# A change to a kernel

A Trainium2 kernel in raw Bass. Each change is traced through the code before it is run; then its result is given, and at the end why.

## The inputs

The reference program's inputs, by name, type and shape:

~~~text
x: float32 [32, 128, 256]
ctx_1024: float32 [32, 128, 256]
condB_tau: float32 [32]
fside_BxS2_0: float32 [32, 128]
condB_pt: float32 [32]
_lenS2: int32 [32]
L0_xcond_Wq: float32 [256, 256]
L0_xcond_bq: float32 [256]
L0_xcond_Wk: float32 [256, 256]
L0_xcond_bk: float32 [256]
L0_xcond_Wv: float32 [256, 256]
L0_xcond_bv: float32 [256]
L0_xcond_Wo: float32 [256, 256]
L0_xcond_bo: float32 [256]
L0_ffn_gate: float32 [256, 8]
L0_ffn_W1: float32 [8, 256, 1024]
L0_ffn_b1: float32 [8, 1024]
L0_ffn_W2: float32 [8, 1024, 256]
L0_ffn_b2: float32 [8, 256]
L0_ffn_Ws1: float32 [256, 1024]
L0_ffn_bs1: float32 [1024]
L0_ffn_Ws2: float32 [1024, 256]
L0_ffn_bs2: float32 [256]
L1_xcond_Wq: float32 [256, 256]
L1_xcond_bq: float32 [256]
L1_xcond_Wk: float32 [256, 256]
L1_xcond_bk: float32 [256]
L1_xcond_Wv: float32 [256, 256]
L1_xcond_bv: float32 [256]
L1_xcond_Wo: float32 [256, 256]
L1_xcond_bo: float32 [256]
L1_ffn_w_gate: float32 [1024, 256]
L1_ffn_w_up: float32 [1024, 256]
L1_ffn_w_down: float32 [256, 1024]
L2_xcond_W_a: float32 [256, 256]
L2_xcond_W_c: float32 [256, 512]
L2_ffn_bn_gamma: float32 [256]
L2_ffn_bn_beta: float32 [256]
L2_ffn_w_q: float32 [2048, 256]
L2_ffn_keys_p: float32 [8, 64, 2, 128]
L2_ffn_down: float32 [16384, 256]
L2_ffn_up: float32 [16384, 256]
L3_xcond_Wq: float32 [256, 256]
L3_xcond_bq: float32 [256]
L3_xcond_Wk: float32 [256, 256]
L3_xcond_bk: float32 [256]
L3_xcond_Wv: float32 [256, 256]
L3_xcond_bv: float32 [256]
L3_xcond_Wo: float32 [256, 256]
L3_xcond_bo: float32 [256]
L3_ffn_gate_w: float32 [8, 256]
L3_ffn_expert_w: float32 [8, 256, 256]
~~~

## The kernel

This version passes the check below. Parts that the changes do not touch are left out, as marked.

~~~python
from contextlib import ExitStack
import concourse.bass as bass
from concourse import mybir
ALU = mybir.AluOpType
ACT = mybir.ActivationFunctionType
F32 = mybir.dt.float32
BF16 = mybir.dt.bfloat16
F16 = mybir.dt.float16
I32 = mybir.dt.int32
U32 = mybir.dt.uint32
AX_X = mybir.AxisListType.X
P = 128
TILES = 32
D = 256
KC = D // P
# ... lines 16 to 18 left out
G = 4
GT = G * P
GROUPS = TILES // G
LN_EPS = 1e-5
class Tally:
    def __init__(self, sem, turn, per):
        self.sem, self.base, self.per, self.n = sem, turn * per, per, 0
# ... lines 26 to 28 left out
    def wait(self, eng):
        eng.wait_ge(self.sem, self.base + self.n)
    def close(self):
# ... lines 32 to 44 stand in the diff
    def wait(self, eng):
        eng.wait_ge(self.loaded, 16 * len(self.sources))
    def free(self):
        self.stack.close()
class Ring:
    def __init__(self, name, sem, banks, uses):
        assert len(uses) % len(banks) == 0
        self.banks, self.uses = banks, uses
        self.n_banks, self.per = len(banks), len(uses)
        self.full = sem(name + "_full")
        self.taken = [sem(f"{name}_taken{b}") for b in range(len(banks))]
        self.at = {u: n for n, u in enumerate(uses)}
    def bank(self, use):
        return self.banks[self.at[use] % self.n_banks]
    def start_empty(self, eng):
        for s in self.taken:
            eng.sem_inc(s, 1)
    def skip(self, eng, use):
        eng.sem_inc(self.full, 1)
        eng.sem_inc(self.taken[self.at[use] % self.n_banks], 1)
# ... lines 65 to 67 left out
    def wait_full(self, eng, turn, use):
        eng.wait_ge(self.full, turn * self.per + self.at[use] + 1)
# ... lines 70 to 73 left out
    def wait_taken(self, eng, turn, use):
        n = self.at[use]
        eng.wait_ge(self.taken[n % self.n_banks], turn * (self.per // self.n_banks) + n // self.n_banks + 2)
# ... lines 77 to 84 left out
def finish_rows(dve, keep, link, t, bst):
    link.wait(dve)
    link.inc(dve.bn_stats(bst[:, :], keep["X"][:, t, :]))
    link.wait(dve)
    link.inc(dve.bn_aggr(keep["MV"][:, t, :], bst[:, :]))
def groups(eng, group):
    for g in range(GROUPS):
# ... lines 92 to 98 stand in the diff
        def sem(name):
            return keep["semaphore"](f"{tag}_{name}")
        def bank(name):
            return ctx.enter_context(nc.psum_tensor(f"{tag}_ps_{name}", [P, 512], F32))
        X, MV, ident, marks = keep["X"], keep["MV"], keep["ident"], keep["marks"]
        wq, wk, wv, wo, bq, bk, bv, bo = (w.at[n] for n in ("wq", "wk", "wv", "wo", "bq", "bk", "bv", "bo"))
        rstd = sb("rstd", [P, TILES])
        nmr = sb("nmr", [P, TILES])
        bq4 = sb("bq4", [P, 2, KC])
        ones_h = sb("ones_h", [P, P], BF16)
# ... lines 109 to 117 stand in the diff
        xn = sb("xn", [P, G, D])
        xnT = sb("xnT", [P, KC, GT])
        kraw = sb("kraw", [P, 2, GT])
        qT = sb("qT", [P, 2, 2, KC, GT])
        kT = sb("kT", [P, 2, KC, GT])
# ... lines 123 to 126 left out
        rden = sb("rden", [P, D])
        oT = sb("oT", [P, 2, KC, P])
# ... lines 129 to 134 stand in the diff
        ps_m = bank("m")
        s_banks = [ps_s[:, r, :, :].rearrange("p c n -> p (c n)") for r in range(4)]
        ctx_loaded = [sem(f"ctx_loaded{s}") for s in range(2)]
        rstd_sq, rstd_ready, norm_ready = sem("rstd_sq"), sem("rstd_ready"), sem("norm_ready")
        bias_ready, bvw_ready, zero_ready = sem("bias_ready"), sem("bvw_ready"), sem("zero_ready")
        bo_full, bo_taken = sem("bo_full"), sem("bo_taken")
# ... lines 141 to 145 left out
        s_full, max_ready, p_ready = sem("s_full"), sem("max_ready"), sem("p_ready")
        t_full, t_taken = sem("t_full"), sem("t_taken")
# ... lines 148 to 153 stand in the diff
        def _(sp):
            def load(g):
                s = g % 2
# ... lines 157 to 166 stand in the diff
                sp.wait_ge(k_ready, KC * (g - 2) + KC)
                sp.wait_ge(delta_ready, g - 1)
                load(g)
        @block.scalar
        def _(act):
            def keys(g, c, src):
                n = g * KC + c
                act.wait_ge(k_full, n + 1)
# ... lines 175 to 181 stand in the diff
                                         scale=rstd[:, t:t + 1], bias=nmr[:, t:t + 1])
                ins.then_inc(xn_ready, 1)
# ... lines 184 to 187 left out
            def queries(g, s, c, src):
                act.wait_ge(q_full, g * KC + c + 1)
                for e in range(2):
                    ins = act.activation(qT[:, s, e, c, :], src, ACT.Identity, scale=marks[:, e:e + 1],
                                         bias=bq4[:, e, c:c + 1])
                ins.then_inc(q_taken, 1)
            def values(g, s, n, src):
                act.wait_ge(v_full, g * 2 + n + 1)
                pairs = v[:, s, n * HEADS:(n + 1) * HEADS, :].rearrange("p a (b e) -> p a b e", b=3)
                act.activation(pairs[:, :, 0:3:2, :], src.rearrange("p (a b e) -> p a b e", b=2, e=DK),
                               ACT.Copy).then_inc(v_taken, 1)
# ... lines 199 to 202 left out
            def outputs(t, parity):
# ... lines 204 to 206 left out
                act.activation(y[:, parity, :], ps_m[:, 0:D], ACT.Copy).then_inc(y_taken, 1)
            def group(g, s):
                more = not is_last(g)
                m = ps_m[:, :]
                for u in range(G):
# ... lines 212 to 230 left out
                        queries(g + 1, 1 - s, u - 1, m)
                    if more and u == 3:
# ... lines 233 to 257 stand in the diff
        @block.gpsimd
        def _(pool):
            def split(g, s):
# ... lines 261 to 267 stand in the diff
                    link.inc(pool.tensor_tensor(piece[:, 2 + n, :], piece[:, n, :],
                                                marks[:, 2 + n:3 + n].broadcast_to([P, GT]), ALU.mult))
                    pool.wait_ge(link.sem, link.base + link.n)
                    ins = pool.tensor_tensor(rest[:, :] if n == 0 else delta3[:, s, :], part, piece[:, 2 + n, :], ALU.add)
# ... lines 272 to 276 left out
            def keys(g, s, c):
                pool.wait_ge(k_taken, g * KC + c + 1)
                pool.tensor_tensor(kT[:, s, c, :], kraw[:, c % 2, :], tau[:, s, :], ALU.mult).then_inc(k_ready, 1)
            def rows(t, parity):
# ... lines 281 to 283 left out
                pool.tensor_tensor(tmp[:, parity:parity + 1, :], x,
                                   bo2[:, :].rearrange("p (a n) -> p a n", a=1), ALU.add).then_inc(tmp_ready, 1)
                pool.wait_ge(tmp_ready, t + 1)
                pool.wait_ge(y_taken, t + 1)
                pool.tensor_tensor(x, y[:, parity, :].rearrange("p (a n) -> p a n", a=1),
                                   tmp[:, parity:parity + 1, :], ALU.add).then_inc(x_ready, 1)
            def group(g, s):
                more = not is_last(g)
                for u in range(G):
# ... lines 293 to 295 left out
                    if not at_start(t, 2):
                        rows(t - 2, u % 2)
                    if more and u == 0:
                        split(g + 1, 1 - s)
            if integers:
                integers.constants(pool)
            split(0, 0)
            for c in range(KC):
                keys(0, 0, c)
            pool.wait_ge(bo_taken, 1)
            groups(pool, group)
            for t in (TILES - 2, TILES - 1):
                rows(t, t % 2)
        @block.tensor
# ... lines 310 to 316 stand in the diff
                ins.then_inc(k_full, 1)
            def columns(g, n, dst):
                pe.wait_ge(xn_ready, g + 1)
                for u in (2 * n, 2 * n + 1):
                    for k in range(KC):
                        at = k * 256 + (u % 2) * P
                        ins = pe.transpose(dst[:, at:at + P], xn[:, u, k * P:(k + 1) * P], ident[:, :])
# ... lines 324 to 330 left out
            def values(s, n, dst):
                for u in range(2):
                    at = (2 * n + u) * P
                    for k in range(KC):
                        ins = pe.matmul(dst[:, u * D:(u + 1) * D], ctx_t[:, s, k, at:at + P], wv[:, k, :],
                                        start=(k == 0), stop=(k == KC - 1))
                ins.then_inc(v_full, 1)
# ... lines 338 to 418 left out
            def group(g, s):
                more = not is_last(g)
                m = ps_m[:, :]
                for u in range(G):
# ... lines 423 to 430 left out
                    if not at_start(t, 2):
# ... lines 432 to 437 left out
                        if integers and t == TOTALS_AT + 1:
                            pe.wait_ge(integers.mean_link, 1)
# ... lines 440 to 450 left out
                    if integers and t == TOTALS_AT:
                        after_second_filler(g, u)
                        integers.totals(pe, ps_m[:, D:D + 3])
# ... lines 454 to 456 left out
            pe.wait_ge(bvw_ready, 2)
# ... lines 458 to 472 stand in the diff
                output_rows(t, t % 2)
        @block.vector
        def _(dve):
# ... lines 476 to 488 left out
            def divide(t, parity):
                dve.wait_ge(o_full, t + 1)
                dve.reciprocal(rden[:, :], ps_o[:, D:2 * D]).then_inc(den_ready, 1)
# ... lines 492 to 501 left out
            def group(g, s):
                for u in range(G):
# ... lines 504 to 508 left out
                    if integers and t == TOTALS_AT:
# ... lines 510 to 534 stand in the diff
            for t in (TILES - 2, TILES - 1):
# ... lines 536 to 540 left out
class BitWeights:
    names = ("gate", "up", "down")
    def __init__(self, nc, keep, w):
        self.stack = ExitStack()
        self.w = w
        self.raw = [w.at[n] for n in self.names]
        def sb(name, shape, dt=F32):
            return self.stack.enter_context(nc.sbuf_tensor(f"bq_{name}", shape, dt, side="right"))
# ... lines 549 to 555 left out
        self.consts, self.sums_ready, self.summed = (
            keep["semaphore"]("bq_consts"), keep["semaphore"]("bq_sums_ready"), keep["semaphore"]("bq_summed"))
        self.mean_link, self.scales_ready = keep["semaphore"]("bq_mean_link"), keep["semaphore"]("bq_scales_ready")
        self.shifted, self.whole, self.clipped = (
            keep["semaphore"]("bq_shifted"), keep["semaphore"]("bq_whole"), keep["semaphore"]("bq_clipped"))
# ... lines 561 to 577 left out
    def scales(self, dve, src):
# ... lines 579 to 583 left out
        dve.reciprocal(self.wscale[:, :], self.wmean[:, 0:3]).then_inc(self.scales_ready, 1)
    def rounded(self, act, i):
        n, q = i // 8, i % 4
        at = slice(q * 512, (q + 1) * 512)
        r = self.raw[n][:, at]
        if i % 8 < 4:
            act.wait_ge(self.scales_ready, 1)
            act.activation(r, r, ACT.Identity, scale=self.wscale[:, n:n + 1], bias=self.shift[:, 0:1]).then_inc(
# ... lines 592 to 600 left out
    def free(self):
        self.stack.close()
TOKENS = TILES * P
EXPERTS = 8
CAPACITY = TOKENS // EXPERTS
SLOTS = CAPACITY // P
# ... lines 607 to 616 left out
def shared_ffn(nc, keep, w, probs, idx, row_dram, sum_dram, load_held, following):
    tag = "sh"
    ROUNDS = 15
    ET = EXPERTS * TILES
    PIECE = TILES // 2
    PIECES = 2 * EXPERTS
    with ExitStack() as ctx:
        def sb(name, shape, dt=F32):
            return ctx.enter_context(nc.sbuf_tensor(f"{tag}_{name}", shape, dt))
        def sem(name):
            return keep["semaphore"](f"{tag}_{name}")
        X, MV, ident = keep["X"], keep["MV"], keep["ident"]
        w1, w2, gate, b1, b2 = (w.at[n] for n in ("w1", "w2", "gate", "b1", "b2"))
        rstd = sb("rstd", [P, TILES])
# ... lines 631 to 639 left out
        before = sb("before", [P, P])
# ... lines 641 to 644 left out
        part = sb("part", [P, 1])
# ... lines 646 to 667 left out
        hi = sb("hi", [P, ET])
        lo = sb("lo", [P, ET], BF16)
# ... lines 670 to 674 left out
        banks = [ctx.enter_context(nc.psum_tensor(f"{tag}_ps{b}", [P, 512], F32)) for b in range(8)]
# ... lines 676 to 682 left out
        rstd_sq, rstd_done = sem("rstd_sq"), sem("rstd_done")
# ... lines 684 to 692 left out
        sum_v = sum_dram.rearrange("(t p) n -> p t n", p=P)
        block = ctx.enter_context(nc.Block())
# ... lines 695 to 718 left out
        def _(pool):
            pool.memset(ones[:, :], 1.0).then_inc(pool_link, 1)
            pool.memset(carry[:, :], 1.0).then_inc(pool_link, 1)
            pool.wait_ge(pool_link, 2)
            pool.affine_select(out=before[:, :], in_=ones[:, :], compare_op=ALU.is_gt, fill=0.0, base=0,
                               pattern=[[1, P]], channel_multiplier=-1).then_inc(consts, 1)
            pool.memset(carry[:, :].rearrange("p (e t) -> p e t", e=EXPERTS)[:, :, 0:1], 0.0).then_inc(consts, 1)
            pool.iota(iota_i[:, :], [[1, P]], base=0, channel_multiplier=0).then_inc(pool_link, 1)
            pool.iota(part_i[:, :], [[0, 1]], base=0, channel_multiplier=1).then_inc(pool_link, 1)
            pool.iota(tile_i[:, :], [[0, EXPERTS], [1, TILES]], base=0, channel_multiplier=0).then_inc(pool_link, 1)
            pool.wait_ge(pool_link, 5)
            pool.tensor_copy(iota[:, :], iota_i[:, :]).then_inc(consts, 1)
            pool.tensor_copy(iota_b[:, :], iota_i[:, :]).then_inc(consts, 1)
            pool.tensor_copy(part[:, :], part_i[:, :]).then_inc(consts, 1)
            pool.tensor_copy(tile_f[:, :], tile_i[:, :]).then_inc(consts, 1)
# ... lines 734 to 837 left out
            def norm(g):
                if g >= 2:
                    dve.wait_ge(row_stored[g % 2], g // 2 * 16)
                    first.wait_full(dve, g - 2, "xt1")
                for u in range(G):
                    t = g * G + u
                    dve.tensor_scalar(row[:, g % 2, u, :], X[:, t, :], MV[:, t, 0:1], rstd[:, t:t + 1], ALU.subtract,
                                      ALU.mult).then_inc(xn_ready, 1)
# ... lines 846 to 995 left out
def load_expert(sp, w, held, s, e):
    one = slice(e, e + 1)
    for name, src in (("w1", w["W1"].rearrange("e (k p) n -> p e k n", p=P)[:, one, :, :]),
                      ("w2", w["W2"].rearrange("e (k p) n -> p e k n", p=P)[:, one, :, :]),
# ... lines 1000 to 1006 stand in the diff
            return ctx.enter_context(nc.sbuf_tensor(f"{tag}_{name}", shape, dt))
        def sem(name):
            return keep["semaphore"](f"{tag}_{name}")
        X, MV, ident = keep["X"], keep["MV"], keep["ident"]
        w1, w2, b1, b2, w_loaded = held["w1"], held["w2"], held["b1"], held["b2"], held["loaded"]
        row = sb("row", [P, 2, SLOTS, ROW])
        score = sb("score", [P, 2, SLOTS])
# ... lines 1014 to 1045 stand in the diff
                pool.tensor_copy(tok[:, s:s + 1, :], idx[:, slice(e, e + 1), :]).then_inc(tok_ready, 1)
                pool.wait_ge(tok_ready, e + 1)
                for c in range(SLOTS):
                    pool.indirect_dma_start(out=row[:, s, c, :], out_offset=None, in_=row_dram[:, :],
                                            in_offset=bass.IndirectOffsetOnAxis(ap=tok[:, s, c:c + 1], axis=0),
                                            ).then_inc(gathered[s], 16)
            gather(0, 0)
            def turn(i, last):
                for s in range(2):
                    e = i * 2 + s
                    if not (last and s == 1):
                        gather(1 - s, e + 1)
                    pool.wait_ge(y_ready, e + 2)
                    for c in range(SLOTS):
# ... lines 1060 to 1067 stand in the diff
        def _(act):
            def columns(e):
# ... lines 1070 to 1074 left out
            def turn(i, last):
                for s in range(2):
                    e = i * 2 + s
                    act.wait_ge(w_loaded[s], i * 64 + 64)
                    for c in range(HCH):
                        main.wait_full(act, e, f"up{c}")
                        main.take(act.activation(hT[:, c, :], main.bank(f"up{c}")[:, :], ACT.Gelu_apprx_tanh,
                                                 bias=b1[:, s, c:c + 1]), f"up{c}")
# ... lines 1083 to 1127 left out
        def _(dve):
            dve.sem_inc(scores_out, 1)
            dve.sem_inc(y_ready, 1)
            dve.sem_inc(y_stored, 2)
            for i in range(0, EXPERTS // 2):
                for s in range(2):
                    e = i * 2 + s
                    dve.wait_ge(gathered[s], (i + 1) * 16 * SLOTS)
# ... lines 1136 to 1139 left out
                    dve.wait_ge(y_stored, e + 1)
                    for u in range(SLOTS):
                        main.wait_full(dve, e, f"y{u}")
                        main.take(dve.tensor_tensor(tmp[:, u, :], main.bank(f"y{u}")[:, 0:D], b2[:, s, :], ALU.add),
                                  f"y{u}")
                    dve.wait_ge(scores_out, e + 2)
                    for u in range(SLOTS):
# ... lines 1147 to 1160 stand in the diff
        def sb(name, shape, dt=F32):
            return ctx.enter_context(nc.sbuf_tensor(f"{tag}_{name}", shape, dt))
        def sem(name):
            return keep["semaphore"](f"{tag}_{name}")
        X, MV, ident = keep["X"], keep["MV"], keep["ident"]
        wmean = integers.wmean
# ... lines 1167 to 1170 left out
        rstd = sb("rstd", [P, TILES])
        nmr = sb("nmr", [P, TILES])
# ... lines 1173 to 1181 left out
        bst = sb("bst", [P, 6])
        banks = [ctx.enter_context(nc.psum_tensor(f"{tag}_ps{b}", [P, 512], F32)) for b in range(8)]
# ... lines 1184 to 1187 left out
        rstd_sq, setup = sem("rstd_sq"), sem("setup")
# ... lines 1189 to 1191 left out
        block = ctx.enter_context(nc.Block())
        @block.sync
        def _(sp):
            following.load(sp)
        @block.scalar
        def _(act):
            def norm(t):
                act.activation(xn[:, t % 2, :], X[:, t, :], ACT.Identity, scale=rstd[:, t:t + 1],
                               bias=nmr[:, t:t + 1]).then_inc(xn_ready, 1)
# ... lines 1201 to 1210 left out
            def h_rounded(t):
                act.wait_ge(asc_ready, t + 1)
                act.activation(hr[:, :], h[:, t % 2, :], ACT.Identity, scale=asc[:, t % 2, 1:2],
                               bias=shift[:, 0:1]).then_inc(hr_ready, 1)
# ... lines 1215 to 1365 left out
def windowed_attention(nc, keep, w, ctxT, following):
    tag = "wa"
    with ExitStack() as ctx:
        def sb(name, shape, dt=F32):
            return ctx.enter_context(nc.sbuf_tensor(f"{tag}_{name}", shape, dt))
        def sem(name):
            return keep["semaphore"](f"{tag}_{name}")
        X, MV, ident = keep["X"], keep["MV"], keep["ident"]
        waT, wc, pt, len_i = (w.at[n] for n in ("waT", "wc", "pt", "len"))
        first_key = sb("first_key", [P, TILES])
        last = sb("last", [P, TILES])
# ... lines 1377 to 1379 left out
        rstd = sb("rstd", [P, TILES])
        ctx_t = sb("ctx_t", [P, 2, KC, GT])
# ... lines 1382 to 1394 left out
        bst = sb("bst", [P, 6])
        banks = [ctx.enter_context(nc.psum_tensor(f"{tag}_ps{b}", [P, 512], F32)) for b in range(8)]
# ... lines 1397 to 1400 left out
        ctx_loaded = [sem(f"ctx_loaded{s}") for s in range(2)]
        pool_link, consts, rstd_sq, setup = sem("pool_link"), sem("consts"), sem("rstd_sq"), sem("setup")
# ... lines 1403 to 1406 left out
        block = ctx.enter_context(nc.Block())
        @block.sync
        def _(sp):
            for g in range(2):
                sp.dma_start(ctx_t[:, g, :, :], ctxT_v[:, :, g * GT:(g + 1) * GT]).then_inc(ctx_loaded[g], 16)
            following.load(sp)
            for g in range(2, GROUPS):
                cp.wait_full(sp, g - 2, "v1")
                sp.dma_start(ctx_t[:, g % 2, :, :], ctxT_v[:, :, g * GT:(g + 1) * GT]).then_inc(ctx_loaded[g % 2], 16)
        @block.gpsimd
        def _(pool):
            pool.iota(iota_i[:, :], [[1, P]], base=0, channel_multiplier=0).then_inc(pool_link, 1)
            pool.wait_ge(pool_link, 1)
            pool.tensor_copy(iota[:, :], iota_i[:, :]).then_inc(consts, 1)
# ... lines 1421 to 1561 left out
            def norm(g):
                if g >= 1:
                    xt.wait_full(dve, g - 1, "xt1")
                for u in range(G):
                    t = g * G + u
                    dve.tensor_scalar(xn[:, u:u + 1, :], X[:, t:t + 1, :], MV[:, t, 0:1],
                                      rstd[:, t:t + 1], ALU.subtract, ALU.mult).then_inc(xn_ready, 1)
# ... lines 1569 to 1646 left out
ECH = PK_EXPERTS // P
PICKS = PK_HEADS * PK_TOP
TB = 16
TP = TB // 2
# ... lines 1651 to 1653 left out
PAIRS = TILES // 2
UNITS = ECH // 2
def product_key_experts(nc, keep, w, experts_w, x_dram):
    tag = "pk"
    with ExitStack() as ctx:
        def sb(name, shape, dt=F32):
            return ctx.enter_context(nc.sbuf_tensor(f"{tag}_{name}", shape, dt))
        def sem(name):
            return keep["semaphore"](f"{tag}_{name}")
        X, MV, ident = keep["X"], keep["MV"], keep["ident"]
# ... lines 1664 to 1667 left out
        rstd = sb("rstd", [P, TILES])
# ... lines 1669 to 1693 left out
        rows = sb("rows", [P, 4, PICKS], F16)
# ... lines 1695 to 1703 left out
        bst = sb("bst", [P, 6])
# ... lines 1705 to 1717 left out
        rstd_sq, setup, xn_ready, stats = sem("rstd_sq"), sem("setup"), sem("xn_ready"), sem("stats")
# ... lines 1719 to 1732 left out
        block = ctx.enter_context(nc.Block())
        @block.sync
        def _(sp):
            for g in range(GROUPS):
                at = slice(g * G * D, (g + 1) * G * D)
                sp.dma_start(x_dram[:, at], X[:, g * G:(g + 1) * G, :].rearrange("p a n -> p (a n)")).then_inc(
                    x_stored[g], 16)
                if g == 1:
                    for dst, src in ((wq, w["wq"]), (keys, w["keys"]), (gamma[:, :], w["gamma"]),
                                     (beta[:, :], w["beta"])):
                        sp.dma_start(dst, src).then_inc(w_loaded, 16)
            for t in range(TILES):
                if t % G == 0:
                    sp.wait_ge(x_stored[t // G], 16)
                if t >= 2:
                    tail.wait_taken(sp, t - 2, "y")
                sp.dma_start(xo[:, t % 2, :], x_dram[:, t * D:(t + 1) * D]).then_inc(xo_loaded[t % 2], 16)
# ... lines 1750 to 1776 left out
            def norm(t):
                for k in range(KC):
                    ins = act.activation(xb[:, t % 2, k, :], XT[:, t // 2, k, t % 2 * P:(t % 2 + 1) * P], ACT.Identity,
                                         scale=bn[:, k, 0:1], bias=bn[:, k, 1:2])
                ins.then_inc(xb_ready, 1)
# ... lines 1782 to 1920 left out
            def norm(g):
                for u in range(G):
                    t = g * G + u
                    if g:
                        xt.wait_full(dve, g - 1, f"xt{u // 2}")
                    dve.tensor_scalar(xn[:, u, :], X[:, t, :], MV[:, t, 0:1], rstd[:, t:t + 1], ALU.subtract,
                                      ALU.mult).then_inc(xn_ready, 1)
# ... lines 1928 to 2080 left out
MOE = 8
def top2_experts(nc, keep, w, out):
    tag = "mo"
    with ExitStack() as ctx:
        def sb(name, shape, dt=F32):
            return ctx.enter_context(nc.sbuf_tensor(f"{tag}_{name}", shape, dt))
        def sem(name):
            return keep["semaphore"](f"{tag}_{name}")
        X, MV, ident = keep["X"], keep["MV"], keep["ident"]
# ... lines 2090 to 2092 left out
        rstd = sb("rstd", [P, TILES])
# ... lines 2094 to 2105 left out
        banks = [ctx.enter_context(nc.psum_tensor(f"{tag}_ps{b}", [P, 512], F32)) for b in range(8)]
# ... lines 2107 to 2110 left out
        rstd_sq = sem("rstd_sq")
# ... lines 2112 to 2120 left out
        block = ctx.enter_context(nc.Block())
        @block.sync
        def _(sp):
            for g in range(0, GROUPS):
                sp.wait_ge(acc_ready, g + 1)
                sp.dma_start(out_v[:, bass.ds(g * G, G), :], acc[:, 1, :, :]).then_inc(stored, 16)
            sp.wait_ge(stored, 16 * (GROUPS + 1))
        @block.gpsimd
        def _(pool):
            pool.iota(iota_i[:, :], [[1, MOE]], base=0, channel_multiplier=0).then_inc(pool_link, 1)
            pool.wait_ge(pool_link, 1)
            pool.tensor_copy(iota[:, :], iota_i[:, :]).then_inc(consts, 1)
# ... lines 2133 to 2191 left out
        def _(dve):
# ... lines 2193 to 2195 left out
            def norm(g):
                if not (isinstance(g, int) and g == 0):
                    first.wait_full(dve, g - 1, "xt1")
                for u in range(G):
                    t = g * G + u
                    dve.tensor_scalar(xn[:, u:u + 1, :], X[:, t:t + 1, :], MV[:, t, 0:1],
                                      rstd[:, t:t + 1], ALU.subtract, ALU.mult).then_inc(xn_ready, 1)
            def weights(g, s):
# ... lines 2204 to 2229 left out
                shape = [P, G, MOE]
# ... lines 2231 to 2241 left out
            def turn(g, s, more):
# ... lines 2243 to 2264 left out
                dve.sem_inc(acc_ready, 1)
# ... lines 2266 to 2269 left out
def build(nc, a, out):
    with ExitStack() as ctx:
        def sb(name, shape, dt=F32):
            return ctx.enter_context(nc.sbuf_tensor(name, shape, dt))
        keep = {"X": sb("X", [P, TILES, D]), "MV": sb("MV", [P, TILES, 2]), "ident": sb("ident", [P, P]),
                "eps": sb("eps", [P, 1]), "marks": sb("marks", [P, 4]), "tau": a["tau"], "delta": a["delta"]}
        X, MV, ident = keep["X"], keep["MV"], keep["ident"]
        in_use = []
        def semaphore(name):
            in_use.append(nc.alloc_semaphore(name))
            return in_use[-1]
        def clear_semaphores():
            nc.clear_and_free_semaphores(in_use)
            nc.all_engine_barrier()
            in_use.clear()
        keep["semaphore"] = semaphore
        def chunked(v):
            return v.rearrange("(k p) n -> p k n", p=P)
        def attention_weights(n):
            w = {k: a[f"L{n}_{k}"] for k in ("wq", "wk", "wv", "wo", "bq", "bk", "bv", "bo")}
            return Ahead(nc, f"a{n}", "left", [
# ... lines 2291 to 2313 stand in the diff
                pool.memset(keep["eps"][:, :], LN_EPS)
# ... lines 2315 to 2339 stand in the diff
            expert_w = {k: a[f"L0_{k}"] for k in ("W1", "W2", "b1", "b2")}
            held = {n: c2.enter_context(nc.sbuf_tensor(f"ro_{n}", shape, F32)) for n, shape in (
                ("w1", [P, 2, KC, HID]), ("w2", [P, 2, HCH, D]), ("b1", [P, 2, HCH]), ("b2", [P, 2, D]))}
            held["loaded"] = [semaphore(f"ro_w_loaded{s}") for s in range(2)]
            def load_held(sp, s):
# ... lines 2345 to 2357 stand in the diff
            ("pt", [P, TILES], F32, a["L2_pt"]), ("len", [P, TILES], I32, a["L2_len"])])
# ... lines 2359 to 2364 stand in the diff
        windowed_attention(nc, keep, win_w, a["ctxT"], experts_w)
        win_w.free()
        clear_semaphores()
# ... lines 2368 to 2370 left out
            "beta": a["L2_beta"]}, experts_w, x_dram)
        experts_w.free()
# ... lines 2373 to 2379 stand in the diff
    import numpy as np
    def rows(v):
# ... lines 2382 to 2384 left out
    a = {"x": np.asarray(i["x"]), "ctxT": turned(np.asarray(i["ctx_1024"]).reshape(TILES * P, D))}
# ... lines 2386 to 2433 left out
~~~

## The check

Each version is built for the chip and then run in the instruction-level simulator with its race detector on. The run must end, and the outputs must be finite and agree with the reference within bounds. A version can fail by a data race, a semaphore race, a deadlock, NaN or inf, wrong values, a read of memory that it has not written, or a refusal by the build. The simulator fills memory that was never written with NaN and refuses most reads of bytes that still belong to an earlier tile.

## Change 1, to the kernel above

~~~diff
--- before.py
+++ after.py
@@ -32,13 +32,18 @@
         assert self.n == self.per, (self.sem, self.n, self.per)
 class Ahead:
     def __init__(self, nc, tag, side, parts):
-        self.stack = ExitStack()
+        self.stack, self.nc, self.tag, self.side = ExitStack(), nc, tag, side
         self.loaded = nc.alloc_semaphore(f"{tag}_w_loaded")
         self.at, self.sources = {}, []
         for name, shape, dt, source in parts:
-            t = self.stack.enter_context(nc.sbuf_tensor(f"{tag}_{name}", shape, dt, side=side))
-            self.at[name] = t
-            self.sources.append((t[tuple(slice(None) for _ in shape)], source))
+            t = self.room(name, shape, dt)
+            self.add(t[tuple(slice(None) for _ in shape)], source)
+    def room(self, name, shape, dt=F32):
+        self.at[name] = self.stack.enter_context(
+            self.nc.sbuf_tensor(f"{self.tag}_{name}", shape, dt, side=self.side))
+        return self.at[name]
+    def add(self, dst, source):
+        self.sources.append((dst, source))
     def load(self, sp):
         for dst, src in self.sources:
             sp.dma_start(dst, src).then_inc(self.loaded, 16)
@@ -92,7 +97,14 @@
         group(g, g % 2)
 def is_last(g):
     return isinstance(g, int) and g == GROUPS - 1
-def attention(nc, keep, tag, w, ctxT, following, load_first=False, integers=None):
+class Arrival:
+    PARTS = ((0, G), (G, 4 * G), (4 * G, TILES))
+    LATE = 2 * G
+    def __init__(self, sems, load=None, x_first=False):
+        self.sems, self.load, self.x_first = sems, load, x_first
+    def wait(self, eng, t):
+        eng.wait_ge(self.sems[t // (TILES // 4)], 16)
+def attention(nc, keep, tag, w, inputs, ctxT, following, load_first=False, integers=None, arrival=None):
     with ExitStack() as ctx:
         def sb(name, shape, dt=F32):
             return ctx.enter_context(nc.sbuf_tensor(f"{tag}_{name}", shape, dt))
@@ -109,9 +121,7 @@
         bvw = sb("bvw", [P, KC, P])
         bo2 = sb("bo2", [P, D])
         ones = sb("ones", [P, 3 * DK])
-        ctx_t = sb("ctx_t", [P, 2, KC, GT])
-        tau = sb("tau", [P, 2, GT])
-        delta = sb("delta", [P, 2, GT])
+        ctx_t, tau, delta = (inputs.at[n] for n in ("ctx_t", "tau", "delta"))
         piece = sb("piece", [P, 4, GT], BF16)
         rest = sb("rest", [P, GT])
         delta3 = sb("delta3", [P, 2, GT], BF16)
@@ -129,6 +139,7 @@
         y = sb("y", [P, 2, D])
         tmp = sb("tmp", [P, 2, D])
         bst = sb("bst", [P, 6])
+        first_bst = sb("first_bst", [P, TILES, 6])
         ps_s = ctx.enter_context(nc.psum_tensor(f"{tag}_ps_s", [P, 4, 4, P], F32))
         ps_t = [bank(f"t{n}") for n in range(2)]
         ps_o = bank("o")
@@ -148,6 +159,15 @@
         o_full, den_ready, o_taken = sem("o_full"), sem("den_ready"), sem("o_taken")
         y_full, y_taken, tmp_ready, x_ready = sem("y_full"), sem("y_taken"), sem("tmp_ready"), sem("x_ready")
         row_link = sem("row_link")
+        stats_link, stats_ready = sem("stats_link"), sem("stats_ready")
+        parts = Arrival.PARTS if arrival else ((0, TILES),)
+        def part_of(g):
+            return [lo <= g * G < hi for lo, hi in parts].index(True)
+        def wait_context(eng, g, s):
+            if g == 0:
+                inputs.wait(eng)
+            else:
+                eng.wait_ge(ctx_loaded[s], (g - s) * 24 + 48 * s)
         ctx_v = ctxT.rearrange("(k p) n -> p k n", p=P)
         block = ctx.enter_context(nc.Block())
         @block.sync
@@ -157,10 +177,12 @@
                 sp.dma_start(ctx_t[:, s, :, :], ctx_v[:, :, g * GT:(g + 1) * GT]).then_inc(ctx_loaded[s], 16)
                 sp.dma_start(tau[:, s, :], keep["tau"][:, g * GT:(g + 1) * GT]).then_inc(ctx_loaded[s], 16)
                 sp.dma_start(delta[:, s, :], keep["delta"][:, g * GT:(g + 1) * GT]).then_inc(ctx_loaded[s], 16)
-            load(0)
             if load_first:
+                inputs.load(sp)
                 w.load(sp)
             load(1)
+            if arrival and arrival.load:
+                arrival.load(sp)
             following.load(sp)
             for g in range(2, GROUPS):
                 sp.wait_ge(v_full, 2 * (g - 2) + 2)
@@ -175,7 +197,13 @@
                 if not at_start(n, 2):
                     act.wait_ge(k_ready, n - 1)
                 act.activation(kraw[:, c % 2, :], src, ACT.Identity, bias=bk[:, c:c + 1]).then_inc(k_taken, 1)
+            def deviations(n):
+                lo, hi = parts[n]
+                if arrival:
+                    act.wait_ge(stats_ready, n + 1)
+                act.activation(rstd[:, lo:hi], MV[:, lo:hi, 1], ACT.Sqrt, bias=keep["eps"][:, 0:1]).then_inc(rstd_sq, 1)
             def norm(g):
+                act.wait_ge(norm_ready, part_of(g) + 1)
                 for u in range(G):
                     t = g * G + u
                     ins = act.activation(xn[:, u:u + 1, :], X[:, t:t + 1, :], ACT.Identity,
@@ -233,25 +261,28 @@
                         values(g + 1, 1 - s, 1, m)
                         if g + 2 < GROUPS:
                             norm(g + 2)
+                    if arrival and t == Arrival.LATE:
+                        deviations(2)
                     if integers and g == 3 and u < 3:
                         integers.magnitudes(act, u)
                     if integers and 0 <= t - ROUND_FROM < 12:
                         integers.rounded(act, 2 * (t - ROUND_FROM))
                         integers.rounded(act, 2 * (t - ROUND_FROM) + 1)
-            act.activation(rstd[:, :], MV[:, :, 1], ACT.Sqrt, bias=keep["eps"][:, 0:1]).then_inc(rstd_sq, 1)
+            deviations(0)
+            norm(0)
             w.wait(act)
             for c in range(KC):
                 keys(0, c, s_banks[c])
-            act.wait_ge(norm_ready, 1)
-            norm(0)
-            values(0, 0, 0, ps_o[:, :])
-            values(0, 0, 1, ps_m[:, :])
             for n in range(2):
                 columns(0, n, ps_t[n][:, :])
             act.wait_ge(bias_ready, 1)
             for c in range(KC):
                 queries(0, 0, c, s_banks[2 + c])
+            if arrival:
+                deviations(1)
             norm(1)
+            values(0, 0, 0, ps_o[:, :])
+            values(0, 0, 1, ps_m[:, :])
             groups(act, group)
             for t in (TILES - 2, TILES - 1):
                 outputs(t, t % 2)
@@ -261,7 +292,7 @@
                 link = Tally(delta_link, g, 5)
                 if not at_start(g, 1):
                     pool.wait_ge(delta_ready, g)
-                pool.wait_ge(ctx_loaded[s], (g - s) * 24 + 48)
+                wait_context(pool, g, s)
                 for n, part in enumerate((delta[:, s, :], rest[:, :])):
                     link.inc(pool.tensor_copy(piece[:, n, :], part))
                     pool.wait_ge(link.sem, link.base + link.n)
@@ -310,7 +341,7 @@
         def _(pe):
             def keys(g, s, c, dst):
                 if c == 0:
-                    pe.wait_ge(ctx_loaded[s], (g - s) * 24 + 48)
+                    wait_context(pe, g, s)
                 for k in range(KC):
                     ins = pe.matmul(dst, wk[:, k, c * P:(c + 1) * P], ctx_t[:, s, k, :], start=(k == 0),
                                     stop=(k == KC - 1))
@@ -458,15 +489,15 @@
             for k in range(KC):
                 ins = pe.matmul(ps_m[:, 0:D], bvw[:, k, :], wo[:, k, :], start=(k == 0), stop=(k == KC - 1))
             ins.then_inc(bo_full, 1)
-            values(0, 0, ps_o[:, :])
-            pe.wait_ge(bo_taken, 1)
-            values(0, 1, ps_m[:, :])
             for n in range(2):
                 columns(0, n, ps_t[n][:, :])
             for c in range(KC):
                 queries(0, c, s_banks[2 + c])
             pe.wait_ge(zero_ready, 4)
             scores(0, 0, 0)
+            values(0, 0, ps_o[:, :])
+            pe.wait_ge(bo_taken, 1)
+            values(0, 1, ps_m[:, :])
             groups(pe, group)
             for t in (TILES - 2, TILES - 1):
                 pe.wait_ge(y_taken, t)
@@ -510,25 +541,64 @@
                         integers.scales(dve, ps_m[:, D:D + 3])
                     if not at_start(t, 2):
                         row_stats(t - 2)
+                    if arrival and t < Arrival.LATE:
+                        lo = 4 * G + 2 * t
+                        arrived_stats(lo, lo + 2)
+                        if t == Arrival.LATE - 1:
+                            dve.sem_inc(stats_ready, 1)
+                    if arrival and t == Arrival.LATE + 1:
+                        scales_of(2)
                     if integers and t >= ROUND_FROM + 5 and (t - ROUND_FROM - 5) % 4 == 0:
                         integers.limited(dve, (t - ROUND_FROM - 5) // 4)
+            stats_done = [0]
+            def arrived_stats(lo, hi):
+                for t in range(lo, hi):
+                    if t == lo or t % (TILES // 4) == 0:
+                        arrival.wait(dve, t)
+                    ins = dve.bn_stats(first_bst[:, t, :], X[:, t, :])
+                ins.then_inc(stats_link, 1)
+                stats_done[0] += 1
+                dve.wait_ge(stats_link, stats_done[0])
+                for t in range(lo, hi):
+                    ins = dve.bn_aggr(MV[:, t, :], first_bst[:, t, :])
+                ins.then_inc(stats_link, 1)
+                stats_done[0] += 1
+                dve.wait_ge(stats_link, stats_done[0])
+            def scales_of(n):
+                lo, hi = parts[n]
+                dve.wait_ge(rstd_sq, n + 1)
+                dve.reciprocal(rstd[:, lo:hi], rstd[:, lo:hi]).then_inc(rstd_ready, 1)
+                dve.wait_ge(rstd_ready, n + 1)
+                dve.scalar_tensor_tensor(nmr[:, lo:hi], MV[:, lo:hi, 0], -1.0, rstd[:, lo:hi], ALU.mult,
+                                         ALU.mult).then_inc(norm_ready, 1)
+            def first_rows():
+                arrived_stats(*parts[0])
+                dve.sem_inc(stats_ready, 1)
+                scales_of(0)
             dve.memset(v[:, :, :, DK:2 * DK], 0.0).then_inc(zero_ready, 1)
             ones_v = ones[:, :].rearrange("p (a b) -> p a b", a=3)
             dve.memset(ones_v[:, 1, :], 0.0).then_inc(zero_ready, 1)
             dve.memset(ones_v[:, 0:3:2, :], 1.0).then_inc(zero_ready, 1)
             dve.memset(ones_h[:, :], 1.0 / DK ** 0.5).then_inc(zero_ready, 1)
+            if arrival and arrival.x_first:
+                first_rows()
             w.wait(dve)
             for k in range(KC):
                 dve.tensor_scalar(bvw[:, k, :], ident[:, :], 0.0, bv[:, k:k + 1], ALU.mult, ALU.add).then_inc(bvw_ready, 1)
             for e in range(2):
                 ins = dve.tensor_scalar(bq4[:, e, :], bq[:, :], marks[:, e:e + 1], None, ALU.mult)
             ins.then_inc(bias_ready, 1)
-            dve.wait_ge(rstd_sq, 1)
-            dve.reciprocal(rstd[:, :], rstd[:, :]).then_inc(rstd_ready, 1)
-            dve.wait_ge(rstd_ready, 1)
-            dve.scalar_tensor_tensor(nmr[:, :], MV[:, :, 0], -1.0, rstd[:, :], ALU.mult, ALU.mult).then_inc(norm_ready, 1)
+            if not arrival:
+                scales_of(0)
+            elif not arrival.x_first:
+                first_rows()
+            if arrival:
+                arrived_stats(*parts[1])
+                dve.sem_inc(stats_ready, 1)
             dve.wait_ge(bo_full, 1)
             dve.tensor_tensor(bo2[:, :], ps_m[:, 0:D], bo[:, :], ALU.add).then_inc(bo_taken, 1)
+            if arrival:
+                scales_of(1)
             softmax(0, 0)
             groups(dve, group)
             divide(TILES - 1, (TILES - 1) % 2)
@@ -1000,7 +1070,7 @@
                       ("b1", w["b1"][:, one, :]), ("b2", w["b2"][:, one, :])):
         dst = held[name][:, s:s + 1, :, :] if name[0] == "w" else held[name][:, s:s + 1, :]
         sp.dma_start(dst, src).then_inc(held["loaded"][s], 16)
-def routed_ffn(nc, keep, w, held, idx, row_dram, sum_dram):
+def routed_ffn(nc, keep, w, held, idx, row_dram, sum_dram, y, tok, scattered, following):
     tag = "ro"
     with ExitStack() as ctx:
         def sb(name, shape, dt=F32):
@@ -1014,32 +1084,22 @@
         xnT = sb("xnT", [P, KC, CAPACITY])
         hT = sb("hT", [P, HCH, CAPACITY])
         tmp = sb("tmp", [P, SLOTS, D])
-        y = sb("y", [P, 2, SLOTS, D])
-        tok = sb("tok", [P, 2, SLOTS], U32)
-        bst = sb("bst", [P, TILES, 6])
         banks = [ctx.enter_context(nc.psum_tensor(f"{tag}_ps{b}", [P, 512], F32)) for b in range(6)]
         first = Ring(f"{tag}_first", sem, banks[0:2], ["xt0", "xt1"])
         main = Ring(f"{tag}_main", sem, banks[2:6], [f"up{c}" for c in range(HCH)] + [f"y{u}" for u in range(SLOTS)])
         gathered = [sem(f"gathered{s}") for s in range(2)]
-        scattered = sem("scattered")
         tok_ready = sem("tok_ready")
         scores_out = sem("scores_out")
         y_stored = sem("y_stored")
         y_ready = sem("y_ready")
-        x_loaded = [sem(f"x_loaded{q}") for q in range(4)]
-        bn_link = sem("bn_link")
-        sum_v = sum_dram.rearrange("(t p) n -> p t n", p=P)
         block = ctx.enter_context(nc.Block())
         @block.sync
         def _(sp):
+            following.load(sp)
             for i in range(1, EXPERTS // 2):
                 for s in range(2):
                     sp.wait_ge(y_ready, (i - 1) * 2 + s + 2)
                     load_expert(sp, w, held, s, i * 2 + s)
-            sp.wait_ge(scattered, 16 * SLOTS * EXPERTS)
-            for q in range(4):
-                part = slice(q * TILES // 4, (q + 1) * TILES // 4)
-                sp.dma_start(X[:, part, :], sum_v[:, part, :]).then_inc(x_loaded[q], 16)
         @block.gpsimd
         def _(pool):
             def gather(s, e):
@@ -1060,8 +1120,9 @@
                         pool.indirect_dma_start(out=sum_dram[:, :], in_=y[:, s, c, :], in_offset=None,
                                                 out_offset=bass.IndirectOffsetOnAxis(ap=tok[:, s, c:c + 1], axis=0),
                                                 compute_op=ALU.add).then_inc(scattered, 16)
-                    pool.wait_ge(scattered, (e + 1) * 16 * SLOTS)
-                    pool.sem_inc(y_stored, 1)
+                    if not (last and s == 1):
+                        pool.wait_ge(scattered, (e + 1) * 16 * SLOTS)
+                        pool.sem_inc(y_stored, 1)
             for i in range(0, EXPERTS // 2):
                 turn(i, i == EXPERTS // 2 - 1)
         @block.scalar
@@ -1147,14 +1208,6 @@
                         main.wait_taken(dve, e, f"y{u}")
                         ins = dve.tensor_scalar(y[:, s, u, :], tmp[:, u, :], score[:, s, u:u + 1], None, ALU.mult)
                     ins.then_inc(y_ready, 1)
-            for t in range(TILES):
-                if t % (TILES // 4) == 0:
-                    dve.wait_ge(x_loaded[t // (TILES // 4)], 16)
-                ins = dve.bn_stats(bst[:, t, :], X[:, t, :])
-            ins.then_inc(bn_link, 1)
-            dve.wait_ge(bn_link, 1)
-            for t in range(TILES):
-                dve.bn_aggr(MV[:, t, :], bst[:, t, :])
 def bit_ffn(nc, keep, integers, following):
     tag = "bf"
     with ExitStack() as ctx:
@@ -2291,23 +2344,30 @@
                 ("wq", [P, KC, D], F32, chunked(w["wq"])), ("wk", [P, KC, D], F32, chunked(w["wk"])),
                 ("wv", [P, KC, D], F32, chunked(w["wv"])), ("bq", [P, KC], F32, w["bq"]), ("bk", [P, KC], F32, w["bk"]),
                 ("bv", [P, KC], F32, w["bv"]), ("wo", [P, KC, D], F32, chunked(w["wo"])), ("bo", [P, D], F32, w["bo"])])
+        def attention_inputs(n, side):
+            ahead = Ahead(nc, f"i{n}", side, [])
+            ahead.add(ahead.room("ctx_t", [P, 2, KC, GT])[:, 0, :, :], chunked(a["ctxT"])[:, :, 0:GT])
+            for m in ("tau", "delta"):
+                ahead.add(ahead.room(m, [P, 2, GT])[:, 0, :], a[m][:, 0:GT])
+            return ahead
         att_w = attention_weights(0)
+        att_in = attention_inputs(0, "left")
+        att_in.add(keep["marks"][:, :], a["marks"])
+        x_loaded = [semaphore(f"x_loaded{q}") for q in range(4)]
+        def load_rows(sp, q, rows, sems):
+            part = slice(q * TILES // 4, (q + 1) * TILES // 4)
+            sp.dma_start(X[:, part, :], rows[:, part, :]).then_inc(sems[q], 16)
         with ExitStack() as c2:
-            x_loaded = [c2.enter_context(nc.semaphore(f"x_loaded{q}")) for q in range(4)]
-            c_loaded = c2.enter_context(nc.semaphore("c_loaded"))
             id_zero = c2.enter_context(nc.semaphore("id_zero"))
-            start_link = c2.enter_context(nc.semaphore("start_link"))
-            bst = c2.enter_context(nc.sbuf_tensor("bst0", [P, TILES, 6], F32))
             block = c2.enter_context(nc.Block())
             @block.sync
             def _(sp):
-                for q in range(4):
-                    part = slice(q * TILES // 4, (q + 1) * TILES // 4)
-                    sp.dma_start(X[:, part, :], a["x"].rearrange("t p d -> p t d")[:, part, :]).then_inc(
-                        x_loaded[q], 16)
-                sp.dma_start(keep["marks"][:, :], a["marks"]).then_inc(c_loaded, 16)
+                rows = a["x"].rearrange("t p d -> p t d")
+                load_rows(sp, 0, rows, x_loaded)
                 att_w.load(sp)
-                sp.wait_ge(c_loaded, 16)
+                att_in.load(sp)
+                for q in range(1, 4):
+                    load_rows(sp, q, rows, x_loaded)
             @block.gpsimd
             def _(pool):
                 pool.memset(ident[:, :], 0.0).then_inc(id_zero, 1)
@@ -2315,25 +2375,19 @@
                 pool.wait_ge(id_zero, 1)
                 pool.affine_select(out=ident[:, :], in_=ident[:, :], compare_op=ALU.not_equal, fill=1.0,
                                    base=0, pattern=[[-1, P]], channel_multiplier=1)
-            @block.vector
-            def _(dve):
-                for t in range(TILES):
-                    if t % (TILES // 4) == 0:
-                        dve.wait_ge(x_loaded[t // (TILES // 4)], 16)
-                    ins = dve.bn_stats(bst[:, t, :], X[:, t, :])
-                ins.then_inc(start_link, 1)
-                dve.wait_ge(start_link, 1)
-                for t in range(TILES):
-                    dve.bn_aggr(MV[:, t, :], bst[:, t, :])
         ffn_w = Ahead(nc, "sh", "right", [
             ("gate", [P, KC, EXPERTS], F32, chunked(a["L0_gate"])), ("w1", [P, KC, HID], F32, chunked(a["L0_Ws1"])),
             ("b1", [P, HCH], F32, a["L0_bs1"]), ("w2", [P, HCH, D], F32, chunked(a["L0_Ws2"])),
             ("b2", [P, D], F32, a["L0_bs2"])])
-        attention(nc, keep, "a0", att_w, a["ctxT"], ffn_w)
+        attention(nc, keep, "a0", att_w, att_in, a["ctxT"], ffn_w, arrival=Arrival(x_loaded, x_first=True))
+        att_in.free()
         att_w.free()
+        clear_semaphores()
         row_dram = nc.dram_tensor("row_dram", (TOKENS, ROW), F32, kind="Internal").ap()
         sum_dram = nc.dram_tensor("sum_dram", (TOKENS, D), F32, kind="Internal").ap()
         att_w = attention_weights(1)
+        scattered = semaphore("ro_scattered")
+        sums_loaded = [semaphore(f"sums_loaded{q}") for q in range(4)]
         with ExitStack() as c2:
             idx = c2.enter_context(nc.sbuf_tensor("idx", [P, EXPERTS, SLOTS], U32))
             probs = c2.enter_context(nc.sbuf_tensor("gate_probs", [P, TILES, EXPERTS], F32))
@@ -2345,13 +2399,20 @@
                 load_expert(sp, expert_w, held, s, s)
             shared_ffn(nc, keep, ffn_w, probs, idx, row_dram, sum_dram, load_held, att_w)
             ffn_w.free()
-            routed_ffn(nc, keep, expert_w, held, idx, row_dram, sum_dram)
-        clear_semaphores()
+            att_in = attention_inputs(1, "right")
+            y = att_in.room("last_y", [P, 2, SLOTS, D])
+            tok = att_in.room("last_tok", [P, 2, SLOTS], U32)
+            routed_ffn(nc, keep, expert_w, held, idx, row_dram, sum_dram, y, tok, scattered, att_in)
+        def load_sums(sp):
+            sp.wait_ge(scattered, 16 * SLOTS * EXPERTS)
+            for q in range(4):
+                load_rows(sp, q, sum_dram.rearrange("(t p) n -> p t n", p=P), sums_loaded)
         bit_w = Ahead(nc, "bw", "right", [
             (n, [P, KC * INNER], F32, a[f"L1_w_{n}"].rearrange("(k p) n -> p k n", p=P))
             for n in BitWeights.names])
         integers = BitWeights(nc, keep, bit_w)
-        attention(nc, keep, "a1", att_w, a["ctxT"], bit_w, integers=integers)
+        attention(nc, keep, "a1", att_w, att_in, a["ctxT"], bit_w, integers=integers,
+                  arrival=Arrival(sums_loaded, load=load_sums))
         att_w.free()
         win_w = Ahead(nc, "ww", "left", [
             ("waT", [P, KC, D], F32, chunked(a["L2_W_aT"])), ("wc", [P, 2 * KC, D], F32, chunked(a["L2_W_c"])),
@@ -2359,6 +2420,7 @@
         bit_ffn(nc, keep, integers, win_w)
         integers.free()
         bit_w.free()
+        att_in.free()
         experts_w = Ahead(nc, "ew", "right", [
             ("downT", [P, KC, PK_EXPERTS], F32, chunked(a["L2_downT"][:, 0:PK_EXPERTS])),
             ("up", [P, ECH, D], F32, a["L2_up"][0:PK_EXPERTS, :].rearrange("(c p) n -> p c n", p=P))])
@@ -2373,7 +2435,9 @@
         att_w = attention_weights(3)
         moe_w = Ahead(nc, "mw", "right", [("gate", [P, KC, MOE], F32, chunked(a["L3_gate"])),
                                  ("we", [P, KC, MOE, D], F32, a["L3_we"])])
-        attention(nc, keep, "a3", att_w, a["ctxT"], moe_w, load_first=True)
+        att_in = attention_inputs(3, "left")
+        attention(nc, keep, "a3", att_w, att_in, a["ctxT"], moe_w, load_first=True)
+        att_in.free()
         att_w.free()
         top2_experts(nc, keep, moe_w, out)
 def lay_out(i):
~~~

### Trace

1. The diff, in order.
- `Ahead`: `room` makes a tensor, `add` appends a (dst, source) pair. `wait` still counts `16 * len(self.sources)`.
- `Arrival`: tile parts (0,4), (4,16), (16,32), `LATE = 8`, and a wait on one of four load semaphores.
- `attention`: `ctx_t`, `tau`, `delta` move into `inputs`; adds `first_bst`, `stats_link`, `stats_ready`, `part_of` and `wait_context`.
- Sync queue: `load(0)` goes, `inputs.load` runs only with `load_first`, and `arrival.load` is added.
- Scalar: `deviations`, a `norm_ready` wait in `norm`, and `values(0, ...)` moved after `norm(1)`.
- Pool and PE: `wait_context`; PE's first values move after the scores.
- Vector: statistics in parts through `arrived_stats`, `scales_of` and `first_rows`.
- `routed_ffn`: `y`, `tok` and `scattered` come from outside; `following.load` is added; the X reload and its statistics go; the last scatter wait goes.
- `build`: `attention_inputs`, `marks` loaded through `att_in`, X in four loads, no first vector block, `clear_semaphores` moved.

2. Counts in `wait_context`. g=1, s=1: (1-1)*24+48 = 48, and `load(1)` gives `ctx_loaded[1]` three increments of 16, which is 48. g=2, s=0: 2*24 = 48, and slot 0's first load under this semaphore is g=2, so 48. g=7, s=1: 6*24+48 = 192; loads 1, 3, 5, 7 give 4*48 = 192. For g=0 the wait is on `inputs.loaded`: 48 for a1 and a3, and 64 for a0, where `marks` is the fourth source. `last_y` and `last_tok` use `room` alone and add no source. The counts agree.

3. Do the parts give scales before use? `part_of`: g=0 is 0, g=1 to 3 is 1, g=4 to 7 is 2. In a0 the vector queue runs `first_rows`: stats of tiles 0 to 3, `stats_ready` 1, `scales_of(0)` waits `rstd_sq` 1. Scalar `deviations(0)` waits `stats_ready` 1 and gives `rstd_sq` 1. Part 1: vector stats of 4 to 15, `stats_ready` 2, then the scalar `deviations(1)`, then `scales_of(1)`. Part 2: at t=0 tiles 16, 17; at t=7 tiles 30, 31 and `stats_ready` 3; scalar at t=8; vector `scales_of(2)` at t=9. `norm(4)` comes at g=2, tiles 8 to 11, near u=3, after `norm_ready` 3. `arrival.wait` for tile 8 uses `sems[1]`, and for tile 16 `sems[2]`. Each `lo` is waited for. The increments that lie between `bn_stats` and `bn_aggr` sit on the last of several vector instructions of one strict FIFO queue. This closes.

4. Can the moved startup lines deadlock? PE: bias product, columns, queries, `scores(0, 0, 0)`, then `values(0, 0)`, `bo_taken`, `values(0, 1)`. Vector gives `bo_taken` after `bo_full` and part 1's stats; the latter need only X loads. Scalar `deviations(1)` needs `stats_ready` 2, which precedes `bo_full` on the vector queue. Scalar then reads `ps_o` and `ps_m` on `v_full`. In a1 `first_rows` needs `sums_loaded`, which needs `scattered` 16*SLOTS*EXPERTS; the last scatters were issued in `routed_ffn`, so the sync wait is met. No cycle shows in these lines.

5. Does the last scatter outlive its memory? With `last and s == 1` skipped, no explicit Pool wait in `routed_ffn` covers the last scatter, which reads `y` and `tok`. Both are in `att_in`, freed after `bit_w`, in stack order on the right: integers, bit_w, att_in. `load_sums` waits for the full scatter count before it reads `sum_dram`. This is ordered.

6. `marks`, a moved load. The old first block issued it with `c_loaded` and ended with `sp.wait_ge(c_loaded, 16)`, so the block did not finish before the bytes landed. Both lines are gone. The new line is `att_in.add(keep["marks"][:, :], a["marks"])`, so `att_in.load(sp)` issues it as the twelfth small load: after the eight of `att_w` and the three others of `att_in`. Its semaphore is `i0_w_loaded`, apart from `a0_w_loaded`. The first block now holds no wait for either.

7. Who reads `marks` in a0? Pool `split(0, 0)` runs `wait_context(pool, 0, 0)`, which is `inputs.wait`, 64: ordered. Scalar `queries` waits `q_full`, and earlier on its queue `keys(0, ...)` waits `k_full`, which PE gives after `inputs.wait`: ordered through PE.

Vector: `ins = dve.tensor_scalar(bq4[:, e, :], bq[:, :], marks[:, e:e + 1], None, ALU.mult)`. Its queue before that holds four memsets, `first_rows()`, `w.wait(dve)` and the `bvw` writes. `w.wait(dve)` asks 128 of `a0_w_loaded`, which the `marks` load does not touch.

8. Could something else order it? `first_rows` waits `x_loaded[0]`, a load issued before the weights, `stats_link` and `rstd_ready` on its own queue, and `rstd_sq` 1 from scalar `deviations(0)`. Scalar reaches `deviations(0)` before `w.wait(act)` and before any PE wait, so no path leads from `inputs.loaded` to the vector queue by then. `inputs` is a new name, so the unchanged omitted lines of the vector block cannot contain a wait on it.

Could the sync queue's order serve? The Trainium skill's DMA page says completion is not FIFO per issuing engine, and that only a DMA's full semaphore count shows its data has landed; here, besides, `marks` is issued after the weights, so the weights' completion would say nothing of it. Could the end of the first block cover it? The same block leaves the weight and X loads in flight, each given its own later wait, and the earlier code carried an explicit `c_loaded` wait; no printed line makes the block end a completion wait. The write of `marks` and the vector read are therefore unordered.

9. Remaining places. In a1 and a3 `marks` was written long before. `bit_w` loads go to the right above `att_in`, so `last_y` is not overwritten. Semaphores live longer now that the clear after `routed_ffn` is gone; the totals lie in omitted lines and cannot be formed.

10. Weighing. The `marks` read by the vector engine in a0 is unordered with its DMA on every schedule, and a race detector would meet it at the first attention. If the load is late on a chip, the vector engine would read stale bytes, giving a bad `bq4`; in the check the race is met first. The forecast is a data race on `marks`.

Verdict before the run: it fails with a data race (chance of passing: 7 in 100).

### Result

The version failed with a data race.

~~~text
RaceCondition: Single-core race (core 0)
READ(marks) without proper synchronization with prior op WRITE(marks) that updates i0_w_loaded to 64, but this READ only waited on i0_w_loaded >= 0. The prior op is SDMA packets on HWDGE queue of SP (qSPDynamicHW) engines 0,1,2,3,4,5,6,7,8,9,10,11,12,13,14,15 (#12 on engine 0).
Prior Instruction I-64 :  SP DMACopy out=[dt.float32@marks_set:[[4, 128], [1, 4]]] in=[dt.float32@in_marks_set:[[4, 128], [1, 4]]] queue=qSPDynamicHW mode=Copy oob_is_err=True cce_op=AluOpType.bypass single_packet=False ant_dge_precooked=True  update:S[i0_w_loaded]+=16
Current Instruction I-4091 : DVE TensorScalarPtr out=[dt.float32@a0_bq4_set:[[4, 128], [1, 2]]] in=[dt.float32@a0_bq_set:[[2, 128], [1, 2]], dt.float32@marks_set:[[4, 128], [1, 1]]] op0=AluOpType.mult reverse0=False op1=AluOpType.bypass reverse1=False apply_transpose=False is_tensor_scalar_addr=False is_scalar_tensor_tensor=False is_tensor_tensor_scan=False negate_second_output=False 
~~~

## Trying a fix

Steps 6 to 8 found this: I-64 is the `marks` load that takes `i0_w_loaded` to 64, and I-4091 is the vector write of `bq4`, whose queue has waited for 0 of it. That queue needs `inputs.wait` first; the printed Pool and scalar readers are ordered.

~~~diff
--- before.py
+++ after.py
@@ -586,4 +586,5 @@
             for k in range(KC):
                 dve.tensor_scalar(bvw[:, k, :], ident[:, :], 0.0, bv[:, k:k + 1], ALU.mult, ALU.add).then_inc(bvw_ready, 1)
+            inputs.wait(dve)
             for e in range(2):
                 ins = dve.tensor_scalar(bq4[:, e, :], bq[:, :], marks[:, e:e + 1], None, ALU.mult)
~~~

The vector queue now waits for all 64 counts in a0, so the `marks` bytes have landed. In a1 and a3 it waits for 48, from loads issued without needing this queue, so no cycle arises. No memory or semaphore is added. The remaining risk is a later fault that the first race hid: the reordered startup values, the statistics in parts, or the last scatter, whose explicit Pool wait is gone, some of which rest on left-out lines. Chance of passing: 77 in 100.

The patched version passed the check.

The pass confirms that one wait on `inputs` before `bq4` is enough for the check; the patched version was not run on a chip. The patch cures the fault and keeps `marks` in `att_in`. It asks for more than `marks` alone: in a0 `bq4` and the vector work behind it also wait for the first `ctx_t`, `tau` and `delta` loads, and in a1 and a3 the wait is not needed for `marks`.

## Why change 1 failed

A wait orders a read after a load if it counts that load's own increments in full, or follows a wait that does; here the vector queue had neither before it read `marks`. The message bears this out, and the Trainium skill's DMA page agrees: only a DMA's full semaphore count shows that its data has landed. Before the change, `sp.wait_ge(c_loaded, 16)` held the sync queue in the first block until the bytes were there. That the end of the block then held the vector queue behind that wait is inferred from the earlier version's pass; no printed line shows it. A chip could read stale `marks` too, giving a wrong `bq4` (not run).

The trace in hindsight. The forecast was right, and steps 6 to 8 decided it: they hold against the message and the patched version's pass. Step 8's statement that no printed line makes the end of the first block a completion wait agrees with the race reported. Step 4 rested partly on left-out lines of `scores` and `softmax`, and step 9 left the semaphore total open; the patched version keeps those lines and adds no semaphore, so both doubts are settled for the check.

To carry over. When a load is moved to another semaphore and its old blocking wait is removed, list every engine that reads the bytes and check that each waits on the new semaphore, or on something that follows such a wait, before its first read.
